# A change to a kernel

A Trainium2 kernel in raw Bass. Each change is traced through the code before it is run; then its result is given, and at the end why.

## The inputs

The reference program's inputs, by name, type and shape:

~~~text
x: float32 [2048, 256]
adj: float32 [2048, 2048]
L0_gnn_weight: float32 [256, 256]
L0_gnn_bias: float32 [256]
L0_gnn_node_w: float32 [256, 1]
L0_gnn_edge_w: float32 [256, 256]
L1_gnn_W_sa: float32 [256, 256]
L1_gnn_a_sa: float32 [1, 512]
L1_gnn_W_gcnb: float32 [256, 256]
L1_gnn_b_gcnb: float32 [256]
L1_gnn_Wa: float32 [1, 512]
L1_gnn_ba: float32 [1]
L1_gnn_Wb: float32 [1, 512]
L1_gnn_bb: float32 [1]
L2_gnn_weight: float32 [256, 256]
L3_gnn_W1: float32 [256, 512]
L3_gnn_b1: float32 [512]
L3_gnn_W2: float32 [512, 512]
L3_gnn_b2: float32 [512]
L3_gnn_W3: float32 [512, 256]
L3_gnn_b3: float32 [256]
~~~

## The kernel

This version passes the check below. Parts that the changes do not touch are left out, as marked.

~~~python
from contextlib import ExitStack
import numpy as np
import concourse.bass as bass
from concourse import mybir
F32 = mybir.dt.float32
F32R = mybir.dt.float32r
BF16 = mybir.dt.bfloat16
F16 = mybir.dt.float16
ALU = mybir.AluOpType
ACT = mybir.ActivationFunctionType
AX_X = mybir.AxisListType.X
RMAX = bass.bass_isa.ReduceOp.max
RADD = bass.bass_isa.ReduceOp.add
HI, LO = 0, 1
class Chain:
    def __init__(self, eng, sem):
        self.eng, self.sem, self.base, self.n = eng, sem, 0, 0
    def link(self, ins):
        ins.then_inc(self.sem, 1)
        self.n += 1
        self.eng.wait_ge(self.sem, self.base + self.n)
    def enter(self, i, per_round):
        self.start, self.per_round = self.base + self.n, per_round
        self.base, self.n = i * per_round + self.start, 0
    def leave(self, rounds):
        assert self.n == self.per_round, (self.n, self.per_round)
        self.base, self.n = self.start + rounds * self.per_round, 0
def wait_from(eng, sem, value):
    if not isinstance(value, int) or value > 0:
        eng.wait_ge(sem, value)
def pause(eng, turns):
    eng.sem_inc(turns, 1)
def tile(tensor, t):
    return tensor[:, bass.ds(t, 1), :].rearrange("p a d -> p (a d)")
def build(nc, x_in, adj_in, w0_in, b0_in, node_in, edge_in, wsa_in, asa_in, wg_in, bg_in,
          wa_in, ba_in, wb_in, bb_in, wl2_in, W1_in, b1_in, W2_in, b2_in, W3_in, b3_in, out):
    N, D = x_in.shape
    HID = W1_in.shape[1]
    P = 128
    T = N // P
    KD = D // P
    KH = HID // P
    CB = 512
    B = N // CB
    TB = CB // P
    HALF = N // 2
    BIG = 9.0e15
# ... lines 48 to 51 left out
    TOP = 16384.0
    RE = 4
# ... lines 54 to 57 left out
    P0_GROUPS = 2 * KD * B + T
# ... lines 59 to 66 left out
    with ctx:
        def sb(stack, name, shape, dt=F32):
            return stack.enter_context(nc.sbuf_tensor(name, shape, dt))
        def pair(stack, name, shape, dt=F32R):
            return [sb(stack, name + n, shape, dt) for n in ("_hi", "_lo")]
        def sem(name):
            return ctx.enter_context(nc.semaphore(name))
        adjT = sb(ctx, "adjT", [P, T, N], BF16)
        x = sb(ctx, "x", [P, T, D])
        ident = sb(ctx, "ident", [P, P])
# ... lines 77 to 87 left out
        xb = sb(ctx, "xb", [P, 2, D])
        brow = sb(ctx, "brow", [P, D])
        gm = sb(ctx, "gm", [P, T])
        g1 = sb(ctx, "g1", [P, 4])
        adjf = sb(ctx, "adjf", [P, 2, HALF])
        room = adjf[:, :, :].rearrange("p a b -> p (a b)")
        def in_room(first, *shape):
            flat = room[:, first:first + int(np.prod(shape))]
# ... lines 96 to 99 left out
        scr = in_room(KD * (2 * D + 6) + 2 * D, D)
        wlf = in_room(0, KD, D)
        W2f = in_room(0, KH, HID)
        W3f = in_room(0, KH, D)
# ... lines 104 to 110 stand in the diff
        pre0 = ExitStack()
        w0x = sb(pre0, "w0x", [P, KD, D + 2])
        we = sb(pre0, "we", [P, KD, D])
        w0s = pair(pre0, "w0s", [P, KD, D + 2])
        wes = pair(pre0, "wes", [P, KD, D])
        xT0 = pair(pre0, "xT0", [P, KD, N])
# ... lines 117 to 131 stand in the diff
        lay1 = ExitStack()
        H = pair(lay1, "H", [P, T, D + 2])
        slrow = sb(lay1, "slrow", [P, N])
        ex = sb(lay1, "ex", [P, T, 4])
# ... lines 136 to 142 left out
        xT1 = pair(pre1, "xT1", [P, KD, N])
        pre1.close()
        main1 = ExitStack()
        nb = sb(main1, "nb", [P, 2, CB], BF16)
        tm = sb(main1, "tm", [P, RE, CB])
        ef = sb(main1, "ef", [P, RE, CB])
        es = pair(main1, "es", [P, RE, CB])
# ... lines 150 to 176 left out
        ps = ctx.enter_context(nc.psum_tensor("ps", [P, 8, CB], F32))
        def bank(n, cols=CB):
            return ps[:, n, 0:cols]
        def g16(t, part, c0=0, cols=HID):
            return G[:, t, :].bitcast(F16)[:, part * HID + c0:part * HID + c0 + cols]
# ... lines 182 to 189 left out
        wp_hi, wp_ready = sem("wp_hi"), sem("wp_ready")
        p0_mm, p0_hi, p0_lo = sem("p0_mm"), sem("p0_hi"), sem("p0_lo")
        node_max, node_gmax, node_neg = sem("node_max"), sem("node_gmax"), sem("node_neg")
        node_exp, node_sum = sem("node_exp"), sem("node_sum")
# ... lines 194 to 200 stand in the diff
        turns = sem("turns")
        act_own, dve_own, pool_own = sem("act_own"), sem("dve_own"), sem("pool_own")
        l0_done, l1_done, l2_done = sem("l0_done"), sem("l1_done"), sem("l2_done")
        h1_done, h2_done = sem("h1_done"), sem("h2_done")
# ... lines 205 to 216 left out
        tmax_ready, gmax_ready, scale_ready = sem("tmax_ready"), sem("gmax_ready"), sem("scale_ready")
# ... lines 218 to 221 left out
        ctx.enter_context(nc.allow_non_contiguous_dma(reason="a few columns of weights and biases"))
        @block.sync
        def _(sp):
            x_tiles = x_in.rearrange("(t p) d -> p t d", p=P)
            for c in range(B):
                sp.dma_start(x[:, TB * c:TB * c + TB, :], x_tiles[:, TB * c:TB * c + TB, :]).then_inc(x_landed[c], 16)
                if c == 0:
                    sp.dma_start(we[:, :, :], w_tiles(edge_in)).then_inc(w0_landed, 16)
                    sp.dma_start(w0x[:, :, 0:D], w_tiles(w0_in)).then_inc(w0_landed, 16)
                    sp.dma_start(w0x[:, :, D:D + 1], w_tiles(node_in)).then_inc(w0_landed, 16)
                    sp.dma_start(brow[:, :], vec_row(b0_in)).then_inc(w0_landed, 16)
            def load_adj(t):
                for k in range(2):
                    wait_from(sp, adj_cast, 2 * (t - 1) + k + 1)
                    sp.dma_start(adjf[:, k, :], adj_in[bass.ds(t * P, P), k * HALF:(k + 1) * HALF]) \
# ... lines 237 to 252 stand in the diff
            sp.dma_start(wgx[:, :, 0:D], w_tiles(wg_in)).then_inc(wt1_landed, 16)
            for g, (w, b) in enumerate(((wa_in, ba_in), (wb_in, bb_in))):
                cols = w.rearrange("a (s k p) -> p s k a", s=2, p=P)
                sp.dma_start(wgx[:, :, D + g:D + g + 1], cols[:, 0, :, :]).then_inc(wt1_landed, 16)
                sp.dma_start(wsx[:, :, D + 2 + g:D + 3 + g], cols[:, 1, :, :]).then_inc(wt1_landed, 16)
            sp.wait_ge(l0_done, 4)
            for g, b in enumerate((ba_in, bb_in)):
                sp.dma_start(bab[:, 0, g:g + 1], vec_row(b)).then_inc(bias1_landed, 16)
            sp.dma_start(brow[:, :], vec_row(bg_in)).then_inc(bias1_landed, 16)
            sp.wait_ge(H_ready, 2)
            sp.dma_start(wlf[:, :, :], w_tiles(wl2_in)).then_inc(wt2_landed, 16)
            sp.wait_ge(l1_done, 4)
            sp.dma_start(W1f[:, :, :], w_tiles(W1_in)).then_inc(wh_landed, 16)
            sp.wait_ge(w_ready, 3)
            sp.dma_start(W2f[:, :, :], w_tiles(W2_in)).then_inc(wh_landed, 16)
            sp.dma_start(b1c[:, :], b1_in.rearrange("(k p) -> p k", p=P)).then_inc(wh_landed, 16)
            sp.dma_start(b2c[:, :], b2_in.rearrange("(k p) -> p k", p=P)).then_inc(wh_landed, 16)
            sp.dma_start(brow[:, :], vec_row(b3_in)).then_inc(wh_landed, 16)
            sp.wait_ge(h1_done, 4)
            sp.dma_start(W3f[:, :, :], w_tiles(W3_in)).then_inc(w3_landed, 16)
            with sp.Fori(0, T // 2) as i:
                for u in range(2):
                    sp.wait_ge(y_normed, 3 * T + 2 * i + u + 1)
                    sp.dma_start(out[bass.ds((2 * i + u) * P, P), :], ob[:, u, :]).then_inc(o_stored[u], 16)
            for u in range(2):
                sp.wait_ge(o_stored[u], 16 * (T // 2))
        @block.gpsimd
        def _(pool):
# ... lines 281 to 289 left out
            def norm_factor(m, u):
                pool.wait_ge(var_ready, m + 1)
                own.link(nc.gpsimd.tensor_tensor(rstd[:, u, 0:1], mv[:, u, 1:2], epsc[:, :], ALU.add))
                nc.gpsimd.tensor_tensor(rstd[:, u, 1:2], rstd[:, u, 0:1], mhalf[:, 0:1], ALU.pow) \
                    .then_inc(rstd_ready, 1)
            def stage_h(t, u):
                wait_from(pool, e_mm, 2 * (t - 1))
                for part in (HI, LO):
                    nc.gpsimd.tensor_copy(hst[part][:, u, :, :],
                                          hT[part][:, :, bass.ds(t * P, P)].bitcast(F32)).then_inc(h_staged, 1)
            def bias_x(t, u, before=0):
                wait_from(pool, xb_used, before + t)
                nc.gpsimd.tensor_tensor(xb[:, u, :], tile(x, t), brow[:, :], ALU.add).then_inc(xb_ready, 1)
            pool.wait_ge(w0_landed, 64)
            for c in range(B):
                pool.wait_ge(x_landed[c], 16)
            pool.wait_ge(p0_lo, KD * (B + 1))
            stage_h(0, 0)
# ... lines 308 to 324 stand in the diff
            pool.wait_ge(l0_done, 4)
            own.link(nc.gpsimd.tensor_tensor(dinv[:, :], deg[:, :, 0], deg[:, :, 1], ALU.add))
            own.link(nc.gpsimd.tensor_tensor(dinv[:, :], dinv[:, :], ones[:, :], ALU.add))
            nc.gpsimd.tensor_tensor(dinv[:, :], dinv[:, :], mhalf[:, :], ALU.pow).then_inc(dinv_ready, 1)
            for t in range(T):
                nc.gpsimd.tensor_scalar(x16[:, HI, t, :], x[:, t, :], XS, None, ALU.mult).then_inc(conv_hi, 1)
            pool.wait_ge(w_ready, 2)
            for part in (HI, LO):
                nc.gpsimd.tensor_copy(wlb[part][:, :, :],
                                      wss[part][:, :, D + 1:D + 2].bitcast(F32).to_broadcast([P, KD, P])) \
                    .then_inc(wlb_ready, 1)
            with pool.Fori(0, B) as b:
                own.enter(b, TB)
                for k in range(TB):
                    norm_factor(T + b * TB + k, k % 2)
            own.leave(B)
            pool.drain().then_inc(l1_done, 1)
            pool.wait_ge(l1_done, 4)
            with pool.Fori(0, T // 2) as i:
                own.enter(i, 2)
                for u in range(2):
                    norm_factor(2 * T + 2 * i + u, u)
            own.leave(T // 2)
# ... lines 348 to 354 stand in the diff
            own.link(nc.gpsimd.tensor_copy(W3s[HI][:, :, :], W3f[:, :, :]))
# ... lines 356 to 362 stand in the diff
            with pool.Fori(0, T // 2 - 1) as i:
                own.enter(i, 2)
                for u in range(2):
                    norm_factor(3 * T + 2 * i + u, u)
                    bias_x(2 * i + 2 + u, u, T)
            own.leave(T // 2 - 1)
            for u in range(2):
                norm_factor(4 * T - 2 + u, u)
        @block.tensor
        def _(pe):
            mm = nc.tensor.matmul
            def project(to, s, cols, w, width, tiles=None):
                tiles = tiles or range(KD)
                for k in tiles:
                    for a, b in ((HI, HI), (HI, LO), (LO, HI)):
                        ins = mm(to, s[a][:, k, cols], w[b][:, k, 0:width],
                                 start=(k == 0 and (a, b) == (HI, HI)),
                                 stop=(k == tiles[-1] and a == LO))
                return ins
            pe.wait_ge(const_ready, 3)
            for n in range(P0_GROUPS):
                if n >= 4:
                    pe.wait_ge(p0_lo, n - 3)
                to = 4 + n % 4
                if n < 2 * B:
                    b, f = n // KD, n % KD
                    pe.wait_ge(x_landed[b], 16)
                    for k in range(TB):
                        ins = nc.tensor.transpose(ps[:, to, k * P:(k + 1) * P],
                                                  x[:, b * TB + k, f * P:(f + 1) * P], ident[:, :])
                elif n < 4 * B:
                    b, o = (n - 2 * B) // KD, n % KD
                    pe.wait_ge(p0_lo, 2 * (b + 1))
                    if n == 2 * B:
                        pe.wait_ge(w_ready, 1)
                    for k in range(KD):
                        for p, q in ((HI, HI), (HI, LO), (LO, HI)):
                            ins = mm(bank(to), wes[p][:, k, o * P:(o + 1) * P], xT0[q][:, k, b * CB:(b + 1) * CB],
                                     start=(k == 0 and (p, q) == (HI, HI)), stop=(k == KD - 1 and p == LO))
                else:
                    t = n - 4 * B
                    ins = project(bank(to, D + 2), xT0, slice(t * P, (t + 1) * P), w0s, D + 2)
                ins.then_inc(p0_mm, 1)
            def scores(t, u, banks):
                pe.wait_ge(h_staged, 2 * (t + 1))
                for c in banks:
                    if c % 2 == 0:
                        wait_from(pe, e_read, 2 * (t - 1) + c // 2 + 1)
                    for k in range(KD):
                        for p, q in ((HI, HI), (HI, LO), (LO, HI)):
                            ins = mm(bank(c), hst[p][:, u, k, :], hT[q][:, k, c * CB:(c + 1) * CB],
# ... lines 414 to 465 stand in the diff
                if n >= 4:
                    pe.wait_ge(p1_hi, n - 3)
                    pe.wait_ge(p1_lo, min(n - 3, P1_SPLITS))
                to = n % 4
                if n < 2 * B:
                    b, f = n // KD, n % KD
                    for k in range(TB):
                        ins = nc.tensor.transpose(ps[:, to, k * P:(k + 1) * P],
                                                  x[:, b * TB + k, f * P:(f + 1) * P], ident[:, :])
                elif n < P1_SPLITS:
# ... lines 476 to 479 left out
                    ins = project(bank(to, D + 4), xT1, slice(t * P, (t + 1) * P), wss, D + 4)
                else:
# ... lines 482 to 484 left out
                    for k in range(KD):
                        for p, q in ((HI, HI), (HI, LO), (LO, HI)):
                            ins = mm(bank(to), wlb[p][:, k, :], xT1[q][:, k, b * CB:(b + 1) * CB],
                                     start=(k == 0 and (p, q) == (HI, HI)), stop=(k == KD - 1 and p == LO))
                ins.then_inc(p1_mm, 1)
            def aggregate_tiles(layer, b, f, jts, diag=False):
                for jt in jts:
                    if jt == 0:
                        wait_from(pe, agg_lo, (layer * B + b) * KD + f - 1)
                    if f == 0 and isinstance(b, int) and b == 0:
                        pe.wait_ge(conv_lo, layer * T + jt + 1)
                    for part in (HI, LO):
                        ins = mm(bank(4 + f), x16[:, part, jt, f * P:(f + 1) * P],
# ... lines 498 to 507 left out
                    if jt == T - 1:
                        ins.then_inc(agg_mm, 1)
            def aggregate(layer, b, f, diag=False):
                aggregate_tiles(layer, b, f, range(T), diag)
            def attend(b, pair):
# ... lines 513 to 515 left out
                for jt in (2 * pair, 2 * pair + 1):
                    for k in range(TB):
                        for p, q in ((HI, HI), (HI, LO), (LO, HI)):
                            ins = mm(bank(k, D + 2), es[p][:, jt % RE, k * P:(k + 1) * P], H[q][:, jt, :],
                                     start=(jt == 0 and (p, q) == (HI, HI)), stop=(jt == T - 1 and p == LO))
                ins.then_inc(e_used, 1)
            def neighbours(b):
                pe.wait_ge(agg_lo, (b + 1) * KD)
                for k in range(TB):
                    project(bank(G_BANK[k], D + 2), agg, slice(k * P, (k + 1) * P), wgs, D + 2).then_inc(g_mm, 1)
            def block1(b):
                first = 0
# ... lines 528 to 560 left out
            def hidden1(b):
                pe.wait_ge(agg_lo, (2 * B + b + 1) * KD)
                for o in range(KH):
                    pe.wait_ge(h_f, 2 + b * KH + o - 1)
                    for k in range(KD):
                        for p, q in ((HI, HI), (HI, LO), (LO, HI)):
                            ins = mm(bank(o % 2), W1s[p][:, k, o * P:(o + 1) * P], agg[q][:, k, :],
                                     start=(k == 0 and (p, q) == (HI, HI)), stop=(k == KD - 1 and p == LO))
                    ins.then_inc(h_mm, 1)
            def rows(b, ws, width):
                for k in range(TB):
                    n = b * TB + k
                    pe.wait_ge(r_copied, 2 + n - 1)
                    for o in range(KH):
                        if k == 0:
                            pe.wait_ge(h_lo, 2 + b * KH + o + 1)
                        for p, q in ((HI, HI), (HI, LO), (LO, HI)):
                            ins = mm(bank(2 + k % 2, width), hh[p][:, o, k * P:(k + 1) * P], ws[q][:, o, :],
                                     start=(o == 0 and (p, q) == (HI, HI)), stop=(o == KH - 1 and p == LO))
                    ins.then_inc(r_mm, 1)
# ... lines 581 to 592 left out
            def hidden2(b, o):
                pe.wait_ge(h_f, 2 + (B + b - 1) * KH + o + 1)
                for jt in range(T):
                    for part in (HI, LO):
                        ins = mm(bank(4 + o), g16(jt, part, o * P, P), adjT[:, jt, bass.ds(b * CB, CB)],
                                 start=(jt == 0 and part == HI), stop=(jt == T - 1 and part == LO))
                ins.then_inc(h_mm, 1)
            for jt in range(T):
                pe.wait_ge(c3_lo, jt + 1)
                for o in range(KH):
                    for part in (HI, LO):
                        ins = mm(bank(4 + o), g16(jt, part, o * P, P), adjT[:, jt, 0:CB],
                                 start=(jt == 0 and part == HI), stop=(jt == T - 1 and part == LO))
                    if jt == T - 1:
                        ins.then_inc(h_mm, 1)
# ... lines 608 to 615 left out
            def out3(t, u):
                wait_from(pe, o3_read, t - 1)
                for jt in range(T):
                    if isinstance(t, int) and t == 0:
                        pe.wait_ge(c3_lo, T + jt + 1)
                    ins = mm(bank(u), adjT[:, jt, bass.ds(t * P, P)], f16[:, jt, :], start=(jt == 0),
                             stop=(jt == T - 1))
                ins.then_inc(o3_mm, 1)
            out3(0, 0)
            out3(1, 1)
            with pe.Fori(1, T // 2) as i:
# ... lines 627 to 629 left out
        def _(act):
            own = Chain(act, act_own)
            for s, n in CREDITS["act"]:
                act.sem_inc(s, n)
            run = nc.scalar.activation
            for n in range(P0_GROUPS):
# ... lines 636 to 642 stand in the diff
                wait_from(act, fill_ready, t - 1)
                for k in range(2):
# ... lines 645 to 676 stand in the diff
                act.wait_ge(p1_mm, n + 1)
                b, f, t = n // KD, n % KD, n - 2 * B
                if n < 2 * B:
                    run(xT1[HI][:, f, b * CB:(b + 1) * CB], bank(n % 4), ACT.Copy).then_inc(p1_hi, 1)
                elif n < P1_SPLITS:
                    own.link(run(vj[:, t, :], ps[:, n % 4, D:D + 1], ACT.Exp, scale=-SLOPE))
                    run(H[HI][:, t, 0:D], bank(n % 4, D), ACT.Copy, scale=vj[:, t, :]).then_inc(p1_hi, 1)
                else:
                    b = n - P1_SPLITS
                    run(slrow[:, b * CB:(b + 1) * CB], bank(n % 4), ACT.Copy).then_inc(p1_hi, 1)
            run(H[HI][:, :, D:D + 1], vj[:, :, :], ACT.Copy).then_inc(H_ready, 1)
            act.wait_ge(ex_ready, 1)
            run(wi[:, :], ex[:, :, 1], ACT.Exp, scale=SLOPE).then_inc(w_exp, 1)
            def agg_high(layer, b, f):
                act.wait_ge(agg_mm, (layer * B + b) * KD + f + 1)
                run(agg[HI][:, f, :], bank(4 + f), ACT.Copy, scale=1.0 / XS).then_inc(agg_hi, 1)
            def edge_exp(b, pair):
                n, s = b * PAIRS + pair, slice(2 * pair % RE, 2 * pair % RE + 2)
# ... lines 695 to 698 left out
                run(ef[:, s, :], tm[:, s, :], ACT.Exp, scale=SLOPE - 1.0).then_inc(ef_ready, 1)
            def gates(b):
                act.wait_ge(g_ev, (b + 1) * TB)
                run(gate[:, :, :], gate[:, :, :], ACT.Tanh, scale=0.5).then_inc(gate_tanh, 1)
            def gated(b):
                act.wait_ge(gate_ready, b + 1)
                for k in range(TB):
                    run(g4[:, k, :], g4[:, k, :], ACT.Copy, scale=gate[:, k, 1:2]).then_inc(gated_ready, 1)
            def sigmoid(b, k):
# ... lines 708 to 711 left out
                run(y[:, k % 2, :], z[:, k, :], ACT.Copy, scale=0.5, bias=0.5).then_inc(sig_ready, 1)
# ... lines 713 to 735 left out
            def conv_high(layer, t, scale):
                if t >= T - TB:
                    act.wait_ge(y_normed, layer * T + t + 1)
                run(x16[:, HI, t, :], x[:, t, :], ACT.Copy, scale=scale).then_inc(conv_hi, 1)
# ... lines 740 to 746 left out
            def relu2(b, tiles=range(TB)):
                for k in tiles:
# ... lines 749 to 751 left out
                    run(xb[:, k % 2, :], bank(k, D), ACT.Relu, scale=dinv[:, bass.ds(n, 1)]).then_inc(relu_ready, 1)
# ... lines 753 to 766 left out
            for f, s in ((W1f[:, :, :], W1s), (W2f, W2s)):
                run(s[HI][:, :, :], f, ACT.Copy).then_inc(wp_hi, 1)
# ... lines 769 to 771 left out
            def hidden(b, o, frm, bias, scale):
                n = b * KH + o
                act.wait_ge(h_mm, n + 1)
                run(hh[HI][:, o, :], bank(frm), ACT.Relu, bias=bias[:, o:o + 1], scale=scale)
                act.wait_ge(h_lo, 2 + n - 1)
                run(hf[:, o % 2, :], bank(frm), ACT.Relu, bias=bias[:, o:o + 1], scale=scale).then_inc(h_f, 1)
            def rows(b, to, first, width):
                for k in range(TB):
                    act.wait_ge(r_mm, b * TB + k + 1)
                    run(tile(to, b * TB + k + first), bank(2 + k % 2, width), ACT.Copy).then_inc(r_copied, 1)
# ... lines 782 to 786 left out
            with act.Fori(1, B) as b:
                agg_high(2, b - 1, 1)
                mid(b - 1)
                agg_high(2, b, 0)
# ... lines 791 to 797 stand in the diff
            act.wait_ge(h1_done, 4)
            for o in range(KH):
                hidden(B, o, 4 + o, b2c, g1[:, 3:4])
            with act.Fori(1, B) as b:
                rows(B + b - 1, F, -B * TB, D)
                for o in range(KH):
# ... lines 804 to 810 stand in the diff
        def _(dve):
            own = Chain(dve, dve_own)
            for s, n in CREDITS["dve"]:
                dve.sem_inc(s, n)
            tt, stt, ts = nc.vector.tensor_tensor, nc.vector.scalar_tensor_tensor, nc.vector.tensor_scalar
            def split(full, parts):
                own.link(nc.vector.tensor_copy(parts[HI][:, :, :], full))
                own.link(tt(parts[LO][:, :, :], full, parts[HI][:, :, :].bitcast(F32), ALU.subtract))
            def low(to, frm, high):
                return tt(to, frm, high.bitcast(F32), ALU.subtract)
            def normed(m, u, to):
                dve.wait_ge(rstd_ready, m + 1)
                ts(to, y[:, u, :], mv[:, u, 0:1], rstd[:, u, 1:2], ALU.subtract, ALU.mult).then_inc(y_normed, 1)
            def y_free(m):
                dve.wait_ge(y_normed, m - 1)
            def moments(u):
                own.link(nc.vector.bn_stats(stats[:, u, :], y[:, u, :]))
                pause(dve, turns)
# ... lines 829 to 832 left out
            own.link(nc.vector.tensor_copy(w0s[HI][:, :, :], w0x[:, :, :]))
            low(w0s[LO][:, :, :], w0x[:, :, :], w0s[HI][:, :, :]).then_inc(w_ready, 1)
            for n in range(P0_GROUPS):
                dve.wait_ge(p0_hi, n + 1)
                b, f, t = n // KD % B, n % KD, n - 4 * B
                if n < 4 * B:
                    s = xT0 if n < 2 * B else hT
                    cols = slice(b * CB, (b + 1) * CB)
# ... lines 841 to 910 stand in the diff
                    own.link(nc.vector.tensor_tensor_reduce(
# ... lines 912 to 917 stand in the diff
            for n in range(2 * B):
                b, f = n // KD, n % KD
                cols = slice(b * CB, (b + 1) * CB)
                dve.wait_ge(p1_hi, n + 1)
                low(xT1[LO][:, f, cols], bank(n % 4), xT1[HI][:, f, cols]).then_inc(p1_lo, 1)
            own.link(nc.vector.tensor_copy(wss[HI][:, :, :], wsx))
            low(wss[LO][:, :, :], wsx, wss[HI][:, :, :]).then_inc(w_ready, 1)
            for n in range(2 * B, P1_SPLITS):
                t = n - 2 * B
                dve.wait_ge(p1_hi, n + 1)
                own.link(nc.vector.tensor_copy(ex[:, t, :], ps[:, n % 4, D:D + 4]))
                stt(H[LO][:, t, 0:D], bank(n % 4, D), vj[:, t, :], H[HI][:, t, 0:D].bitcast(F32),
                    ALU.mult, ALU.subtract).then_inc(p1_lo, 1)
                dve.wait_ge(conv_hi, t + 1)
                stt(x16[:, LO, t, :], x[:, t, :], XS, x16[:, HI, t, :], ALU.mult, ALU.subtract) \
# ... lines 933 to 935 left out
            own.link(tt(ex[:, :, 2:4], ex[:, :, 2:4], bab[:, :, :].to_broadcast([P, T, 2]), ALU.add))
# ... lines 937 to 940 left out
            low(H[LO][:, :, D:D + 1], vj[:, :, :], H[HI][:, :, D:D + 1]).then_inc(H_ready, 1)
            dve.wait_ge(dinv_ready, 1)
            ts(dsc[:, :], dinv[:, :], XS, None, ALU.mult).then_inc(dsc_ready, 1)
# ... lines 944 to 947 left out
            def agg_low(layer, b, f):
                dve.wait_ge(agg_hi, (layer * B + b) * KD + f + 1)
                stt(agg[LO][:, f, :], bank(4 + f), 1.0 / XS, agg[HI][:, f, :].bitcast(F32),
                    ALU.mult, ALU.subtract).then_inc(agg_lo, 1)
            def edge_scores(b, pair):
# ... lines 953 to 955 left out
                for jt in (j0, j0 + 1):
                    stt(tm[:, jt % RE, :], slrow[:, bass.ds(b * CB, CB)], ex[:, jt, 0:1], nb[:, jt % 2, :],
                        ALU.add, ALU.max).then_inc(tm_ready, 1)
                dve.wait_ge(tm_ready, 2 * (b * PAIRS + pair + 1))
            def edge_low(b, pair):
# ... lines 961 to 963 left out
                low(es[LO][:, s, :], ef[:, s, :], es[HI][:, s, :]).then_inc(es_lo, 1)
            def neighbours(b):
                for k in range(TB):
# ... lines 967 to 969 left out
                    tt(gate[:, k, :], ps[:, G_BANK[k], D:D + 2], tile(ex, n)[:, 2:4], ALU.add).then_inc(g_ev, 1)
            def make_gates(b):
                dve.wait_ge(gate_tanh, b + 1)
                ts(gate[:, :, :], gate[:, :, :], 0.5, 0.5, ALU.mult, ALU.add).then_inc(gate_ready, 1)
# ... lines 974 to 1048 left out
            low(wls[LO][:, :, :], wlf[:, :, :], wls[HI][:, :, :]).then_inc(w_ready, 1)
            def block2(b, between=lambda k: None):
                for k in range(TB):
# ... lines 1052 to 1056 left out
                    tt(y[:, k % 2, :], xb[:, k % 2, :], tile(x, n), ALU.add).then_inc(y2_ready, 1)
# ... lines 1058 to 1073 left out
            for n, (f, s) in enumerate(((W1f[:, :, :], W1s), (W2f, W2s))):
                dve.wait_ge(wp_hi, n + 1)
                low(s[LO][:, :, :], f, s[HI][:, :, :]).then_inc(wp_ready, 1)
            dve.drain().then_inc(l2_done, 1)
            dve.wait_ge(l2_done, 4)
            def hidden_low(b):
                for o in range(KH):
                    dve.wait_ge(h_f, 2 + b * KH + o + 1)
                    low(hh[LO][:, o, :], hf[:, o % 2, :], hh[HI][:, o, :]).then_inc(h_lo, 1)
            def rows_max(b, of, ahead, first=0):
                for k in range(TB):
                    n = b * TB + k
                    dve.wait_ge(r_copied, 2 + n + 1)
                    nc.vector.tensor_reduce(gm[:, bass.ds(n - first, 1)], tile(of, n - first + ahead), AX_X,
# ... lines 1088 to 1096 stand in the diff
                hidden_low(b - 1)
                rows_max(b - 1, G, AHEAD)
                agg_low(2, b, 0)
            agg_low(2, B - 1, 1)
            hidden_low(B - 1)
# ... lines 1102 to 1108 stand in the diff
                    .then_inc(c3_lo, 1)
            hidden_low(B)
            with dve.Fori(1, B) as b:
                rows_max(B + b - 1, F, 0, T)
                hidden_low(B + b)
# ... lines 1114 to 1120 stand in the diff
                    .then_inc(c3_lo, 1)
            def final3(t, u):
                y_free(3 * T + t)
                dve.wait_ge(o3_mm, t + 1)
                dve.wait_ge(xb_ready, T + t + 1)
                stt(y[:, u, :], bank(u, D), g1[:, 3:4], xb[:, u, :], ALU.mult, ALU.add).then_inc(xb_used, 1)
                dve.wait_ge(xb_used, T + t + 1)
                stt(y[:, u, :], ps[:, u, D:2 * D], g1[:, 3:4], y[:, u, :], ALU.mult, ALU.add).then_inc(o3_read, 1)
                dve.wait_ge(o3_read, t + 1)
                moments(u)
            def store3(t, u, stored):
                wait_from(dve, o_stored[u], 16 * stored)
                normed(3 * T + t, u, ob[:, u, :])
# ... lines 1134 to 1163 left out
~~~

## The check

Each version is built for the chip and then run in the instruction-level simulator with its race detector on. The run must end, and the outputs must be finite and agree with the reference within bounds. A version can fail by a data race, a semaphore race, a deadlock, NaN or inf, wrong values, a read of memory that it has not written, or a refusal by the build. The simulator fills memory that was never written with NaN and refuses most reads of bytes that still belong to an earlier tile.

## Change 1, to the kernel above

~~~diff
--- before.py
+++ after.py
@@ -104,7 +104,9 @@
         ob = in_room(KH * D, 2, D)
         lay0 = ExitStack()
         hT = pair(lay0, "hT", [P, KD, N])
-        sup = sb(lay0, "sup", [P, T, 2 * D], F32R)
+        sup = sb(lay0, "sup", [P, T, 2 * D], F16)
+        supf = sb(lay0, "supf", [P, T, D])
+        smax = sb(lay0, "smax", [P, T])
         nl = sb(lay0, "nl", [P, T])
         nst = sb(lay0, "nst", [P, 5])
         hst = pair(lay0, "hst", [P, 2, KD, P])
@@ -117,15 +119,18 @@
         pre0.close()
         main0 = ExitStack()
         em = sb(main0, "em", [P, 2, N])
-        PT = pair(main0, "PT", [P, T, P])
+        ph, pl = (sb(main0, name, [P, 2, N], F16) for name in ("ph", "pl"))
         adjb = sb(main0, "adjb", [P, 2, N], BF16)
         fill = sb(main0, "fill", [P, N], BF16)
         mx = sb(main0, "mx", [P, 2, 2])
-        negm = sb(main0, "negm", [P, 2])
-        Z = sb(main0, "Z", [P, 2])
+        negm = sb(main0, "negm", [P, T])
+        Z = sb(main0, "Z", [P, T])
         rowf = sb(main0, "rowf", [P, 2, 3])
         main0.close()
         lay0.close()
+        turned = supf[:, :, :].rearrange("p t d -> p (t d)").bitcast(F16).rearrange("p (a t q) -> p a t q", a=4, t=T)
+        def PT(part, u):
+            return turned[:, 2 * u + part, :, :]
         lay123 = ExitStack()
         x16 = sb(lay123, "x16", [P, 2, T, D], F16)
         agg = pair(lay123, "agg", [P, KD, CB])
@@ -194,7 +199,8 @@
         h_staged, e_mm, e_read, e_maxed = sem("h_staged"), sem("e_mm"), sem("e_read"), sem("e_maxed")
         adj_cast, adjT_landed = sem("adj_cast"), [sem(f"adjT_landed{u}") for u in range(2)]
         fill_ready, exp_done = sem("fill_ready"), sem("exp_done")
-        pt_tr, pt_hi, pt_lo = sem("pt_tr"), sem("pt_hi"), sem("pt_lo")
+        p_hi, p_lo, sup_hi, sup_lo = sem("p_hi"), sem("p_lo"), sem("sup_hi"), sem("sup_lo")
+        PT_landed = [[sem(f"PT_landed{u}_{part}") for part in (HI, LO)] for u in range(2)]
         pv_mm, pv_read, xb_ready, xb_used = sem("pv_mm"), sem("pv_read"), sem("xb_ready"), sem("xb_used")
         y_normed = sem("y_normed")
         var_ready, rstd_ready = sem("var_ready"), sem("rstd_ready")
@@ -237,16 +243,32 @@
                         .then_inc(adj_landed[k], 16)
             def transpose_adj(t, u):
                 sp.wait_ge(adj_cast, 2 * t + 2)
+                pause(sp, turns)
                 sp.dma_start_transpose(adjT[:, :, bass.ds(t * P, P)], adjb[:, u, :]).then_inc(adjT_landed[u], 16)
+            def transpose_p(t, u):
+                for part, of, done in ((HI, ph, p_hi), (LO, pl, p_lo)):
+                    sp.wait_ge(done, 2 * t + 2)
+                    pause(sp, turns)
+                    if part == HI:
+                        wait_from(sp, pv_mm, t - 1)
+                        pause(sp, turns)
+                    sp.dma_start_transpose(PT(part, u), of[:, u, :]).then_inc(PT_landed[u][part], 16)
             sp.wait_ge(p0_lo, P0_GROUPS)
             load_adj(0)
             load_adj(1)
             transpose_adj(0, 0)
-            with sp.Fori(0, T // 2 - 1) as i:
+            sp.wait_ge(sup_lo, TB)
+            def turn(i):
                 for u in range(2):
+                    transpose_p(2 * i + u, u)
+                    transpose_adj(2 * i + 1 + u, 1 - u)
                     load_adj(2 * i + 2 + u)
-                    transpose_adj(2 * i + 1 + u, 1 - u)
+            turn(0)
+            with sp.Fori(1, T // 2 - 1) as i:
+                turn(i)
+            transpose_p(T - 2, 0)
             transpose_adj(T - 1, 1)
+            transpose_p(T - 1, 1)
             sp.wait_ge(adj_cast, 2 * T)
             sp.dma_start(wsx[:, :, 0:D], w_tiles(wsa_in)).then_inc(wt1_landed, 16)
             sp.dma_start(arow, asa_in.to_broadcast([P, 2 * D])).then_inc(wt1_landed, 16)
@@ -308,17 +330,24 @@
             stage_h(1, 1)
             pool.wait_ge(node_max, 1)
             nc.gpsimd.partition_all_reduce(nst[:, 1:2], nst[:, 0:1], P, RMAX).then_inc(node_gmax, 1)
+            pool.wait_ge(tmax_ready, 1)
+            nc.gpsimd.partition_all_reduce(g1[:, 1:2], g1[:, 0:1], P, RMAX).then_inc(gmax_ready, 1)
             pool.wait_ge(node_exp, 1)
             nc.gpsimd.partition_all_reduce(nst[:, 4:5], nst[:, 3:4], P, RADD).then_inc(node_sum, 1)
+            stage_h(2, 0)
             bias_x(0, 0)
-            with pool.Fori(0, T // 2 - 1) as i:
-                own.enter(i, 2)
+            stage_h(3, 1)
+            bias_x(1, 1)
+            with pool.Fori(1, T // 2 - 1) as i:
+                own.enter(i - 1, 2)
                 for u in range(2):
                     stage_h(2 * i + 2 + u, u)
-                    bias_x(2 * i + 1 + u, 1 - u)
-                    norm_factor(2 * i + u, u)
-            own.leave(T // 2 - 1)
-            bias_x(T - 1, 1)
+                    norm_factor(2 * i + u - 2, u)
+                    bias_x(2 * i + u, u)
+            own.leave(T // 2 - 2)
+            for t in (T - 4, T - 3):
+                norm_factor(t, t % 2)
+                bias_x(t + 2, t % 2)
             norm_factor(T - 2, 0)
             norm_factor(T - 1, 1)
             pool.drain().then_inc(l0_done, 1)
@@ -348,7 +377,7 @@
             pool.drain().then_inc(l2_done, 1)
             pool.wait_ge(l2_done, 4)
             pool.drain().then_inc(h1_done, 1)
-            pool.wait_ge(tmax_ready, 1)
+            pool.wait_ge(tmax_ready, 2)
             nc.gpsimd.partition_all_reduce(g1[:, 1:2], g1[:, 0:1], P, RMAX).then_inc(gmax_ready, 1)
             pool.wait_ge(h1_done, 4)
             pool.wait_ge(w3_landed, 16)
@@ -356,7 +385,7 @@
             nc.gpsimd.tensor_tensor(W3s[LO][:, :, :], W3f[:, :, :], W3s[HI][:, :, :].bitcast(F32), ALU.subtract) \
                 .then_inc(wp_ready, 1)
             pool.drain().then_inc(h2_done, 1)
-            pool.wait_ge(tmax_ready, 2)
+            pool.wait_ge(tmax_ready, 3)
             nc.gpsimd.partition_all_reduce(g1[:, 1:2], g1[:, 0:1], P, RMAX).then_inc(gmax_ready, 1)
             bias_x(0, 0, T)
             bias_x(1, 1, T)
@@ -414,52 +443,28 @@
                                      start=(k == 0 and (p, q) == (HI, HI)), stop=(k == KD - 1 and p == LO))
                     if c % 2:
                         ins.then_inc(e_mm, 1)
-            def weighted(t, u, between=lambda: None):
-                def turn(g):
-                    n = t * TB + g
-                    if g == 0:
-                        pe.wait_ge(exp_done, t + 1)
-                    wait_from(pe, pt_lo, n - 1)
-                    for j in range(4):
-                        jt = 4 * g + j
-                        ins = nc.tensor.transpose(ps[:, 4 + g % 2, j * P:(j + 1) * P],
-                                                  em[:, u, jt * P:(jt + 1) * P], ident[:, :])
-                    ins.then_inc(pt_tr, 1)
-                def times(g):
-                    pe.wait_ge(pt_lo, t * TB + g + 1)
-                    if g == 0:
-                        wait_from(pe, pv_read, t)
-                    for j in range(4):
-                        jt = 4 * g + j
-                        for part in ((HI, LO) if jt == 0 else (LO, HI)):
-                            if part == HI:
-                                ins = mm(bank(7), PT[HI][:, jt, :], sup[:, jt, :], start=(jt == 0),
-                                         stop=(jt == T - 1))
-                            else:
-                                ins = mm(bank(7, D), PT[LO][:, jt, :], sup[:, jt, 0:D], start=False, stop=False,
-                                         skip_group_check=True)
-                    return ins
-                turn(0)
-                turn(1)
-                between()
-                times(0)
-                turn(2)
-                times(1)
-                turn(3)
-                times(2)
-                times(3).then_inc(pv_mm, 1)
-            def round0(t, u):
-                if isinstance(t, int) and t == 0:
-                    scores(t, u, range(B))
-                    return
-                scores(t, u, range(B - 1))
-                weighted(t - 1, 1 - u, lambda: scores(t, u, (B - 1,)))
-            round0(0, 0)
-            round0(1, 1)
-            with pe.Fori(0, T // 2 - 1) as i:
+            def weighted(t, u, seen):
+                wait_from(pe, pv_read, t - 1)
+                for part in (HI, LO):
+                    pe.wait_ge(PT_landed[u][part], 16 * (seen + 1))
+                for jt in range(T):
+                    ins = mm(bank(6 + u), PT(HI, u)[:, jt, :], sup[:, jt, :], start=(jt == 0), stop=False,
+                             skip_group_check=True)
+                    ins = mm(bank(6 + u, D), PT(LO, u)[:, jt, :], sup[:, jt, 0:D], start=False, stop=(jt == T - 1),
+                             skip_group_check=True)
+                ins.then_inc(pv_mm, 1)
+            scores(0, 0, range(B))
+            scores(1, 1, range(B))
+            pe.wait_ge(sup_lo, TB)
+            def two_rows(i):
                 for u in range(2):
-                    round0(2 * i + 2 + u, u)
-            weighted(T - 1, 1)
+                    scores(2 * i + u, u, range(B))
+                    weighted(2 * i + u - 2, u, i - 1)
+            two_rows(1)
+            with pe.Fori(2, T // 2) as i:
+                two_rows(i)
+            weighted(T - 2, 0, T // 2 - 1)
+            weighted(T - 1, 1, T // 2 - 1)
             pe.drain().then_inc(l0_done, 1)
             pe.wait_ge(l0_done, 4)
             for n in range(P1_GROUPS):
@@ -636,7 +641,7 @@
                 act.wait_ge(p0_mm, n + 1)
                 b, f, t = n // KD % B, n % KD, n - 4 * B
                 to = (xT0[HI][:, f, b * CB:(b + 1) * CB] if n < 2 * B else
-                      hT[HI][:, f, b * CB:(b + 1) * CB] if n < 4 * B else sup[:, t, 0:D])
+                      hT[HI][:, f, b * CB:(b + 1) * CB] if n < 4 * B else supf[:, t, :])
                 run(to, bank(4 + n % 4, CB if n < 4 * B else D), ACT.Copy).then_inc(p0_hi, 1)
             def cast(t, u, used):
                 wait_from(act, adjT_landed[u], 16 * used)
@@ -645,32 +650,31 @@
                     act.wait_ge(adj_landed[k], 16 * (t + 1))
                     run(adjb[:, u, k * HALF:(k + 1) * HALF], adjf[:, k, :], ACT.Copy,
                         accum_out=tile(deg, t)[:, k:k + 1]).then_inc(adj_cast, 1)
-            def pt_high(t, g):
-                act.wait_ge(pt_tr, t * TB + g + 1)
-                run(PT[HI][:, 4 * g:4 * g + 4, :], bank(4 + g % 2).rearrange("p (a b) -> p a b", b=P), ACT.Copy) \
-                    .then_inc(pt_hi, 1)
-            def round0(t, u, used):
-                if not (isinstance(t, int) and t == 0):
-                    for g in range(4):
-                        pt_high(t - 1, g)
+            def round0(t, u, seen, more=True):
                 act.wait_ge(e_maxed, t + 1)
-                wait_from(act, pv_read, t - 1)
-                run(em[:, u, :], em[:, u, :], ACT.Exp, bias=negm[:, u:u + 1], accum_out=Z[:, u:u + 1]) \
+                run(em[:, u, :], em[:, u, :], ACT.Exp, bias=negm[:, bass.ds(t, 1)], accum_out=Z[:, bass.ds(t, 1)]) \
                     .then_inc(exp_done, 1)
-                if used is not None:
-                    cast(t + 1, 1 - u, used)
+                wait_from(act, PT_landed[u][HI], 16 * seen)
+                act.wait_ge(exp_done, t + 1)
+                for h in range(2):
+                    run(ph[:, u, h * HALF:(h + 1) * HALF], em[:, u, h * HALF:(h + 1) * HALF], ACT.Copy, scale=TOP) \
+                        .then_inc(p_hi, 1)
+                if more:
+                    cast(t + 1, 1 - u, seen + u)
             cast(0, 0, 0)
             act.wait_ge(node_neg, 1)
             run(nl[:, :], nl[:, :], ACT.Exp, bias=nst[:, 2:3], accum_out=nst[:, 3:4]).then_inc(node_exp, 1)
             round0(0, 0, 0)
-            round0(1, 1, 1)
+            act.wait_ge(scale_ready, 1)
+            for c in range(TB):
+                rows0 = slice(c * T // TB, (c + 1) * T // TB)
+                run(sup[:, rows0, 0:D], supf[:, rows0, :], ACT.Copy, scale=g1[:, 2:3]).then_inc(sup_hi, 1)
+            round0(1, 1, 0)
             with act.Fori(1, T // 2 - 1) as i:
                 for u in range(2):
-                    round0(2 * i + u, u, i + u)
+                    round0(2 * i + u, u, i)
             round0(T - 2, 0, T // 2 - 1)
-            round0(T - 1, 1, None)
-            for g in range(4):
-                pt_high(T - 1, g)
+            round0(T - 1, 1, T // 2 - 1, more=False)
             act.drain().then_inc(l0_done, 1)
             act.wait_ge(l0_done, 4)
             for n in range(P1_GROUPS):
@@ -791,7 +795,7 @@
             agg_high(2, B - 1, 1)
             mid(B - 1)
             act.drain().then_inc(h1_done, 1)
-            act.wait_ge(scale_ready, 1)
+            act.wait_ge(scale_ready, 2)
             for t in range(T):
                 wait_from(act, c3_lo, t - AHEAD + 1)
                 run(g16(t, HI), G[:, t + AHEAD, :], ACT.Copy, scale=g1[:, 2:3]).then_inc(c3_hi, 1)
@@ -804,7 +808,7 @@
                     hidden(B + b, o, 4 + o, b2c, g1[:, 3:4])
             rows(2 * B - 1, F, -B * TB, D)
             act.drain().then_inc(h2_done, 1)
-            act.wait_ge(scale_ready, 2)
+            act.wait_ge(scale_ready, 3)
             for t in range(T):
                 run(f16[:, t, 0:D], F[:, t, :], ACT.Copy, scale=g1[:, 2:3]).then_inc(c3_hi, 1)
         @block.vector
@@ -841,70 +845,84 @@
                     low(s[LO][:, f, cols], bank(4 + n % 4), s[HI][:, f, cols]).then_inc(p0_lo, 1)
                 else:
                     own.link(nc.vector.tensor_copy(nl[:, t:t + 1], ps[:, 4 + n % 4, D:D + 1]))
-                    low(sup[:, t, D:2 * D], bank(4 + n % 4, D), sup[:, t, 0:D]).then_inc(p0_lo, 1)
+                    nc.vector.tensor_reduce(smax[:, t:t + 1], bank(4 + n % 4, D), AX_X, ALU.max,
+                                            apply_absolute_value=True).then_inc(p0_lo, 1)
             nc.vector.reduce_max(nst[:, 0:1], nl[:, :], AX_X).then_inc(node_max, 1)
+            dve.wait_ge(p0_lo, P0_GROUPS)
+            nc.vector.reduce_max(g1[:, 0:1], smax[:, :], AX_X).then_inc(tmax_ready, 1)
             dve.wait_ge(node_gmax, 1)
             ts(nst[:, 2:3], nst[:, 1:2], -1.0, None, ALU.mult).then_inc(node_neg, 1)
+            def scale_of(n):
+                dve.wait_ge(gmax_ready, n)
+                own.link(ts(g1[:, 3:4], g1[:, 1:2], 1e-30, 1.0 / TOP, ALU.max, ALU.mult))
+                nc.vector.reciprocal(g1[:, 2:3], g1[:, 3:4]).then_inc(scale_ready, 1)
             def masked_max(t, u, h):
                 dve.wait_ge(e_mm, 2 * t + h + 1)
-                wait_from(dve, pv_mm, t - 1)
                 pause(dve, turns)
                 banks = ps[:, 2 * h:2 * h + 2, :].rearrange("p a b -> p (a b)")
                 cols = slice(h * HALF, (h + 1) * HALF)
                 nc.vector.tensor_tensor_reduce(out=em[:, u, cols], in0=banks, in1=fill[:, cols], scale=1.0,
                                                scalar=-3.0e38, op0=ALU.add, op1=ALU.max,
                                                accum_out=mx[:, u, h:h + 1]).then_inc(e_read, 1)
-            def pt_low(t, g):
-                dve.wait_ge(pt_hi, t * TB + g + 1)
-                c = slice(4 * g, 4 * g + 4)
-                low(PT[LO][:, c, :], bank(4 + g % 2).rearrange("p (a b) -> p a b", b=P), PT[HI][:, c, :]) \
-                    .then_inc(pt_lo, 1)
+            def p_low(t, u, seen):
+                wait_from(dve, PT_landed[u][LO], 16 * seen)
+                for h in range(2):
+                    dve.wait_ge(p_hi, 2 * t + h + 1)
+                    cols = slice(h * HALF, (h + 1) * HALF)
+                    stt(pl[:, u, cols], em[:, u, cols], TOP, ph[:, u, cols], ALU.mult, ALU.subtract).then_inc(p_lo, 1)
             def final0(t, u):
                 dve.wait_ge(exp_done, t + 1)
-                own.link(ts(rowf[:, u, 0:1], negm[:, u:u + 1], BIG / 2, nl[:, bass.ds(t, 1)], ALU.is_lt, ALU.mult))
-                own.link(nc.vector.reciprocal(rowf[:, u, 1:2], Z[:, u:u + 1]))
+                own.link(ts(rowf[:, u, 0:1], negm[:, bass.ds(t, 1)], BIG / 2, nl[:, bass.ds(t, 1)], ALU.is_lt, ALU.mult))
+                own.link(nc.vector.reciprocal(rowf[:, u, 1:2], Z[:, bass.ds(t, 1)]))
                 own.link(tt(rowf[:, u, 2:3], rowf[:, u, 0:1], rowf[:, u, 1:2], ALU.mult))
                 dve.wait_ge(pv_mm, t + 1)
                 dve.wait_ge(xb_ready, t + 1)
-                stt(y[:, u, :], bank(7, D), rowf[:, u, 2:3], xb[:, u, :], ALU.mult, ALU.add).then_inc(xb_used, 1)
+                stt(y[:, u, :], bank(6 + u, D), rowf[:, u, 2:3], xb[:, u, :], ALU.mult, ALU.add).then_inc(xb_used, 1)
                 dve.wait_ge(xb_used, t + 1)
-                stt(y[:, u, :], ps[:, 7, D:2 * D], rowf[:, u, 2:3], y[:, u, :], ALU.mult, ALU.add) \
+                stt(y[:, u, :], ps[:, 6 + u, D:2 * D], rowf[:, u, 2:3], y[:, u, :], ALU.mult, ALU.add) \
                     .then_inc(pv_read, 1)
                 dve.wait_ge(pv_read, t + 1)
                 moments(u)
-            def round0(t, u):
-                first = isinstance(t, int) and t == 0
-                if not (isinstance(t, int) and t < 2):
-                    normed(t - 2, u, tile(x, t - 2))
+            def maxima(t, u):
                 dve.wait_ge(adj_cast, 2 * t + 2)
                 ts(fill[:, :], adjb[:, u, :], -1.0, BIG, ALU.add, ALU.mult).then_inc(fill_ready, 1)
                 dve.wait_ge(fill_ready, t + 1)
                 masked_max(t, u, 0)
-                if not first:
-                    pt_low(t - 1, 0)
-                    pt_low(t - 1, 1)
                 masked_max(t, u, 1)
                 dve.wait_ge(e_read, 2 * t + 2)
-                ts(negm[:, u:u + 1], mx[:, u, 0:1], mx[:, u, 1:2], -1.0, ALU.max, ALU.mult).then_inc(e_maxed, 1)
-                if not first:
-                    pt_low(t - 1, 2)
-                if not first:
-                    pt_low(t - 1, 3)
-                    final0(t - 1, 1 - u)
+                ts(negm[:, bass.ds(t, 1)], mx[:, u, 0:1], mx[:, u, 1:2], -1.0, ALU.max, ALU.mult).then_inc(e_maxed, 1)
+            def round0(t, u, seen):
+                maxima(t, u)
+                if not (isinstance(t, int) and t < 5):
+                    normed(t - 5, 1 - u, tile(x, t - 5))
+                if not (isinstance(t, int) and t < 3):
+                    final0(t - 3, 1 - u)
+                p_low(t, u, seen)
             LINKS0 = 4
-            round0(0, 0)
+            maxima(0, 0)
+            scale_of(1)
             dve.wait_ge(node_sum, 1)
             own.link(nc.vector.reciprocal(nst[:, 3:4], nst[:, 4:5]))
+            own.link(ts(nst[:, 3:4], nst[:, 3:4], g1[:, 3:4], 1.0 / TOP, ALU.mult, ALU.mult))
             own.link(ts(nl[:, :], nl[:, :], nst[:, 3:4], None, ALU.mult))
-            round0(1, 1)
-            with dve.Fori(0, T // 2 - 1) as i:
-                own.enter(i, 2 * LINKS0)
+            p_low(0, 0, 0)
+            for c in range(TB):
+                rows0 = slice(c * T // TB, (c + 1) * T // TB)
+                dve.wait_ge(sup_hi, c + 1)
+                stt(sup[:, rows0, D:2 * D], supf[:, rows0, :], g1[:, 2:3], sup[:, rows0, 0:D], ALU.mult, ALU.subtract) \
+                    .then_inc(sup_lo, 1)
+            for t in range(1, 6):
+                round0(t, t % 2, t // 2)
+            with dve.Fori(3, T // 2) as i:
+                own.enter(i - 3, 2 * LINKS0)
                 for u in range(2):
-                    round0(2 * i + 2 + u, u)
-            own.leave(T // 2 - 1)
-            normed(T - 2, 0, x[:, T - 2, :])
-            for g in range(4):
-                pt_low(T - 1, g)
+                    round0(2 * i + u, u, i)
+            own.leave(T // 2 - 3)
+            normed(T - 5, 1, x[:, T - 5, :])
+            final0(T - 3, 1)
+            normed(T - 4, 0, x[:, T - 4, :])
+            final0(T - 2, 0)
+            normed(T - 3, 1, x[:, T - 3, :])
             dve.wait_ge(wt1_landed, 7 * 16)
             for k in range(KD):
                 for g, c in ((0, D), (1, 0)):
@@ -912,6 +930,7 @@
                         out=scr, in0=wsx[:, k, 0:D], in1=arow[:, c:c + D], scale=1.0, scalar=0.0,
                         op0=ALU.mult, op1=ALU.add, accum_out=wsx[:, k, D + g:D + g + 1]))
             final0(T - 1, 1)
+            normed(T - 2, 0, x[:, T - 2, :])
             normed(T - 1, 1, x[:, T - 1, :])
             dve.drain().then_inc(l0_done, 1)
             dve.wait_ge(l0_done, 4)
@@ -1088,9 +1107,7 @@
                                             ALU.max, apply_absolute_value=True).then_inc(r_maxed, 1)
             def scales(n):
                 nc.vector.reduce_max(g1[:, 0:1], gm[:, :], AX_X).then_inc(tmax_ready, 1)
-                dve.wait_ge(gmax_ready, n)
-                own.link(ts(g1[:, 3:4], g1[:, 1:2], 1e-30, 1.0 / TOP, ALU.max, ALU.mult))
-                nc.vector.reciprocal(g1[:, 2:3], g1[:, 3:4]).then_inc(scale_ready, 1)
+                scale_of(n)
             agg_low(2, 0, 0)
             with dve.Fori(1, B) as b:
                 agg_low(2, b - 1, 1)
@@ -1102,7 +1119,7 @@
             rows_max(B - 1, G, AHEAD)
             dve.wait_ge(r_maxed, T)
             dve.drain().then_inc(h1_done, 1)
-            scales(1)
+            scales(2)
             for t in range(T):
                 dve.wait_ge(c3_hi, t + 1)
                 stt(g16(t, LO), G[:, t + AHEAD, :], g1[:, 2:3], g16(t, HI), ALU.mult, ALU.subtract) \
@@ -1114,7 +1131,7 @@
             rows_max(2 * B - 1, F, 0, T)
             dve.wait_ge(r_maxed, 2 * T)
             dve.drain().then_inc(h2_done, 1)
-            scales(2)
+            scales(3)
             for t in range(T):
                 dve.wait_ge(c3_hi, T + t + 1)
                 stt(f16[:, t, D:2 * D], F[:, t, :], g1[:, 2:3], f16[:, t, 0:D], ALU.mult, ALU.subtract) \
~~~

### Trace

**Step 1, the hunks.**
- Tensors: `sup` becomes F16. New `supf` and `smax`; `ph` and `pl` replace the tensor pair `PT`; `negm` and `Z` grow to `[P, T]`. `PT(part, u)` becomes an F16 view of the bytes of `supf`.
- Semaphores: `pt_*` go; `p_hi`, `p_lo`, `sup_hi`, `sup_lo` and four `PT_landed` arrive.
- SP: `transpose_p`, a wait on `sup_lo`, a new order of transposes and loads.
- Pool: an early reduction of `g1`, reordered `stage_h`/`bias_x`/`norm_factor`; later `tmax_ready` waits raised by one.
- PE: `weighted` reads DMA-turned tiles, banks 6 and 7.
- ACT: `supf`, `ph`, `sup` halves; `scale_ready` waits raised by one.
- DVE: `smax`, `scale_of`, `p_low`, `final0` three rounds late, `normed` five late.

**Step 2, sizes.** The old four groups of four tiles give T = 16, so N = 2048, B = 4 and TB = 4. `bank(7)` held 2D columns, so D = 256 and KD = 2. `sup` was 32 KiB; now 16 KiB plus `supf` 16 KiB. The `PT` pair was 16 KiB; `ph` and `pl` are 8 KiB each. Growth is `smax` 64 bytes plus 56 for each of `negm` and `Z`, before padding. The total cannot be formed because tensor lines are left out. The printed large tensors of this phase make about 203 KiB, so the room is not wide, but growth is under 0.3 KiB.

**Step 3, the view.** `supf` has 4096 fp32, thus 8192 F16 = 4·16·128, so `turned` fits exactly. Can a transpose overwrite `supf` before it is read? ACT reads it for `sup_hi`, DVE for `sup_lo` after `dve.wait_ge(sup_hi, c + 1)`. SP has `sp.wait_ge(sup_lo, TB)` before `turn(0)`, and four increments follow both readers. Closed.

**Step 4, projection phase.** For n ≥ 16, ACT writes `supf[:, t, :]`, then DVE after `p0_hi` copies the `nl` column and reduces the bank into `smax`. The reduction carries `p0_lo`, and PE waits n-3 before reusing a bank. DVE waits `p0_lo` 32 before reducing `smax`. Pool reduces after `tmax_ready` 1; `scale_of(1)` waits `gmax_ready` 1. Its reciprocal is not linked; is the later DVE read of `g1[:, 2:3]` stale? ACT waited for `scale_ready` 1 before `sup_hi`, and DVE waits for `sup_hi`. That chain orders it. `g1[:, 3:4]` is linked before its use in `nst`.

**Step 5, transpose legality.** The Trainium skill's page DMA: Bandwidth & Descriptors requires 2-byte types, an SBUF destination, HWDGE, and one transposing stream at a time. `ph`, `pl` and `adjb` are all 2-byte, and every transpose is issued from SP. Output `[P, T, P]` from `[P, N]` has the same form as for `adjT`, and gives `PT[p, jt, i] = ph[i, jt*P + p]`, the stationary layout needed.

**Step 6, completion counts.** Can two transposes in flight share `PT_landed[u][HI]`? Transpose t needs `p_hi` 2t+2; ACT writes that `ph` only after 16·seen landed. For t = 0, 1 seen is 0, for 6 it is 3, for 15 it is 7. DVE does the same for LO in `p_low`. Thus each semaphore has one transfer in flight, and PE waits 16, ..., 128.

**Step 7, reuse of buffers.**
- PT slot u: `wait_from(sp, pv_mm, t - 1)` at t = 2 requires one finished `weighted`, that of t = 0. LO is issued after the same wait.
- `ph[:, u]`: the DVE read in `p_low(t-2)` precedes `e_maxed` t+1 on DVE, which ACT awaits. ScalarE and VectorE queues are strict FIFO, and the wait on `fill_ready` between makes completion explicit.
- `em[:, u]`: PE no longer reads it, so the dropped `pv_mm` wait had that purpose only. `p_low(t-2)` waited for both `p_hi`, thus ACT's reads ended before `masked_max(t)`.
- `negm` and `Z`: one column per t, so ACT's dropped `pv_read` wait is not needed.
- `adjb`: cast t+1 uses `seen + u`; t = 1 gives 1 for buffer 0, t = 2 gives 1 for buffer 1. Both match.

**Step 8, PSUM.** Banks 6 and 7 held projection groups. Before `weighted(0)` PE waits `sup_lo` 4, which DVE issues after all its projection reads. The first HI matmul has start set and covers all 512 columns; LO then adds on columns 0:256 whose bits are set. `pv_read` ≥ t-1 protects the bank read by `final0(t-2)`. The stop of columns D:2D is never set; the page PSUM — Partial Sum Buffer says `last_mm` has no observable effect, and all these matmuls skip the group check.

**Step 9, deadlock at the start.** ACT casts row 0, then row 1 in `round0(0)`; SP issued `load_adj(1)` before waiting on `sup_lo`. DVE passes `maxima(0)`, `scale_of(1)`, `p_low(0)`. Nothing here depends on SP after its wait.

Pool's `bias_x(1, 1)` waits `xb_used` 1, produced by `final0(0)` in DVE round 3. Does round 3 need Pool beyond that point? It needs `stage_h(3)` and `xb_ready` 1, both earlier. Next, `bias_x(2)` needs `final0(1)` in round 4, which needs `stage_h(4)`, issued before it. Round 5 needs `stage_h(5)`, after `bias_x(2)`; its `normed(0)` needs `norm_factor(0)`, also earlier. `bias_x(3)` needs `final0(2)` of round 5, whose `xb_ready` 3 is present. The pattern advances one per round.

**Step 10, SP and the tail.** In `turn(0)`, `transpose_p(1,1)` needs `p_hi` 4 and `p_lo` 4, then `transpose_adj(2)` needs cast 2, fed by `load_adj(2)` earlier. The loop's last trip, i = 6, loads row 15. Afterwards rows 14 and 15 are turned; `pv_mm` 14 comes from `weighted(13)` after `scores(15)`. PE's `weighted(15)` needs `pv_read` 14 from `final0(13)`. DVE issues that after round 15; its `xb_ready` 14 comes in Pool's trip i = 6 after `final0(12)`. Then `bias_x(14)`, `final0(14)`, `bias_x(15)` alternate without a cycle. The seven `wt1` loads follow SP's last transpose, which does not need `final0(15)`.

**Step 11, chains.** Pool runs six trips of two links, `enter(i - 1, 2)` and `leave(6)`. DVE runs i = 3..7, five trips of eight links: three in `final0`, one in `moments`. `p_low` has none. `normed(t-2)` precedes `final0(t)` each time, so `y[:, u]` is free; the first links of `final0` wait past it. Norm counts cover 0..15 on both engines.

**Step 12, values.** `sup` is at most 16384 in size and `ph` too, inside F16. The product carries TOP / `g1[:, 3]`, and `nst[:, 3]` is multiplied by `g1[:, 3]` / TOP. HI·HI, HI·LO and LO·HI are all present, with about 22 bits in each split. Later scales use counts 2 and 3 on all three engines, matching `scales(2)` and `scales(3)`.

**Step 13, weighing.** No fault was found. The riskiest new access is the DMA write into `supf` bytes through `PT`, closed by `sp.wait_ge(sup_lo, TB)` and then by `wait_from(sp, pv_mm, t - 1)`. What stays open is the unseen SBUF total and the check's view of the skipped groups. The forecast is that the version should pass.

Verdict before the run: it passes the check (chance of passing: 82 in 100).

### Result

The version passed the check. It also gave the right result on a Trainium2 chip.

## Why change 1 passed

A near version failed with a data race:

~~~text
RaceCondition: Single-core race (core 0)
READ(em) without proper synchronization with prior op WRITE(em) which is Activation instruction #36, but this READ is only synchronized with Activation instructions through #34.
Prior Instruction I-3927 : ACT Activation wait:S[e_maxed]>=1 out=[dt.float32@em_set:[[4096, 128], [1, 2048]], dt.float32@Z_set:[[16, 128], [1, 1]]] in=[dt.float32@em_set:[[4096, 128], [1, 2048]], dt.float32@negm_set:[[16, 128], [1, 1]], 1, 0] func=ActivationFunctionType.Exp  update:S[exp_done]++1
[cut]
~~~

From that version to this one:

~~~diff
--- before.py
+++ after.py
@@ -656,4 +656,5 @@
                     .then_inc(exp_done, 1)
                 wait_from(act, PT_landed[u][HI], 16 * seen)
+                act.wait_ge(exp_done, t + 1)
                 for h in range(2):
                     run(ph[:, u, h * HALF:(h + 1) * HALF], em[:, u, h * HALF:(h + 1) * HALF], ACT.Copy, scale=TOP) \
~~~

The easiest break lies inside ACT's `round0`. The exponential rewrites `em[:, u, :]` in place with `.then_inc(exp_done, 1)`, and the next ACT work reads halves of the same bytes into `ph`. Before the change PE read `em` behind `pe.wait_ge(exp_done, t + 1)`, so the new same-engine read needed its own fence: `act.wait_ge(exp_done, t + 1)`.

The near version lacks only that line. Its message names the prior write as the Exp that waits for `e_maxed` at 1, hence row 0. The READ is synchronized only through Activation instruction #34, while the write is #36. The message does not print the reader; it is likely the first `ph` copy. At row 0, `wait_from(act, PT_landed[u][HI], 16 * seen)` has value 0 and emits nothing. Later it concerns only an older DMA.

The deciding rule, that queue order on one engine does not order a read after a write, is what the message enforces. The VectorE page measures the same hazard on DVE, and on ScalarE for an accumulator output used as `scale`. It gives no measurement of this exact ACT pair, and the near version on a chip is not run. DVE's `p_low` is covered through `p_hi`, which follows the fenced exponential.

The trace in hindsight. The forecast was right. Steps 3, 6 and 7 close the real reuse risks of `supf`, `PT` and `ph`; the recounts hold: T = 16, `P0_GROUPS` 32, 128 as the last `PT_landed` value, six Pool trips and five DVE trips. The gap is step 7: it treats `em` against the next overwrite, but never asks whether ACT's own copy may read what ACT's exponential has just written, and the deciding wait is never quoted. Step 11's four links rest partly on the left-out lines of `moments`. The result settles the doubts of step 13 about the SBUF total and the check's view of the skipped groups.

To carry over. When a raw Bass change adds a read on the same engine that has just written the buffer, look for a wait or an explicit drain that covers that write; neither queue order nor a wait on an older DMA supplies it.
